# A change to a kernel

A Trainium2 kernel in raw Bass. Each change is traced through the code before it is run; then its result is given, and at the end why.

## The inputs

From the reference program:

~~~python
kernel_name = 'mk_xattn_ffn_d1_seqx_r4_bff9a6'
~~~

The reference program's inputs, by name, type and shape:

~~~text
x: float32 [8, 112, 256]
ctx_1024: float32 [8, 375, 256]
mask_Bx1xSxS2_ff0: float32 [8, 1, 112, 375]
L0_xattn_wo_w: float32 [256, 256]
L0_xattn_wo_b: float32 [256]
L0_ffn_gw: float32 [256, 32]
L0_ffn_gb: float32 [32]
L0_ffn_w1: float32 [32, 256, 128]
L0_ffn_b1: float32 [32, 128]
L0_ffn_w3: float32 [32, 256, 128]
L0_ffn_b3: float32 [32, 128]
L0_ffn_w2: float32 [32, 128, 256]
L0_ffn_b2: float32 [32, 256]
L0_ffn_sw1: float32 [256, 256]
L0_ffn_sb1: float32 [256]
L0_ffn_sw3: float32 [256, 256]
L0_ffn_sb3: float32 [256]
L0_ffn_sw2: float32 [256, 256]
L0_ffn_sb2: float32 [256]
~~~

## The kernel

This version passes the check below. Parts that the changes do not touch are left out, as marked.

~~~python
from contextlib import ExitStack
import concourse.bass as bass
from concourse import mybir
ALU = mybir.AluOpType
ACT = mybir.ActivationFunctionType
AX = mybir.AxisListType
F32 = mybir.dt.float32
F32R = mybir.dt.float32r
P = 128
BANK = 512
HEADS = 16
TOPK = 4
KEEP_GROUPS = 4
GROUPS = 8
EPS = 1e-5
BIG = 3.0e38
def xattn_moe_kernel(nc, x, ctx, mask, wo_w, wo_b, gw, gb, w1, b1, w3, b3, w2, b2,
                     sw1, sb1, sw3, sb3, sw2, sb2, out):
    B, S, D = x.shape
    SK = ctx.shape[1]
    SKE = SK + SK % 2
    KT = 3
    KP = SK // KT
    DH = D // HEADS
    DK = D // P
    E, _, INTER = w1.shape
    VC = 32
    NSH = sw1.shape[1] // INTER
    NE = E + NSH
    GE = E // GROUPS
    T = B * S
    NCH = 2
    CB = B // NCH
    CT = CB * S
    assert KP * KT == SK and INTER == P and DK == 2 and DH == 16 and NSH == 2 and CT <= BANK and B % 2 == 0
    NH = 2 * HEADS
    T_LAG, C_LAG, PV_LAG = 3, 3, 5
    RING = 8
    SR, TR = 2, 2
    PR = 4
    NKU = HEADS // 2
    NQU = 2
    NPREP = NKU + NQU
    PREP_AT = [0, 1, 2, 3, 5, 7, 9, 11, 12, 13]
    DRAIN_AT = PV_LAG - 1
    TAIL = (("turn", 2, "DVE"), ("ctxT", 4, "ACT"), ("proj", 6, "DVE"))
# ... lines 47 to 57 left out
    NAUX = len(aux_plan(False, False))
    def aux_base(i):
        return NPREP if isinstance(i, int) and i == 0 else NPREP + NAUX * i - len(TAIL)
    def aux_bank(i, j):
        return (aux_base(0 if isinstance(i, int) and i == 0 else 1) + j) % 2
# ... lines 63 to 73 left out
    def copied_by_dve(n):
        return n % 2 == 0
    def copies(n):
        d = sum(copied_by_dve(k) for k in range(n)) if n >= 0 else -sum(copied_by_dve(k) for k in range(n, 0))
        return d, n - d
    D_PAIR, A_PAIR = copies(NH)
    NSTEPS = NH + DRAIN_AT + TAIL[-1][1] + 1
    def wait(eng, s, value):
        if not isinstance(value, int) or value > 0:
            eng.wait_ge(s, value)
    scratch = nc.dram_tensor("gate_rows", (NE, T), F32, kind="Internal").ap()
    with ExitStack() as st:
        def sb(name, shape, dt=F32):
            return st.enter_context(nc.sbuf_tensor(name, shape, dt))
        def sem(name):
            return st.enter_context(nc.semaphore(name))
        ps = st.enter_context(nc.psum_tensor("ps", [P, 8, BANK], F32))
# ... lines 91 to 99 left out
        b1r = sb("b1r", [NE, P])
        b3r = sb("b3r", [NE, P])
        b1T = sb("b1T", [P, NE])
        b3T = sb("b3T", [P, NE])
# ... lines 104 to 111 left out
        const_in = sem("const_in")
# ... lines 113 to 149 left out
        def waits_apart(eng, *waits):
            values = [eng.to_reg(v) for _, v in waits]
            eng.wait_ge(ident_ok, 1)
            for (s, _), v in zip(waits, values):
                eng.wait_ge(s, v)
        PT_BANK = SR
        AUX = SR + TR
        SUM_BANK = AUX + 2
        assert SUM_BANK + 2 == 8
        def attention(block, sba):
            ctx_sb = sba("ctx_sb", [KP, 2, KT, D])
            mask_sb = sba("mask_sb", [S, 2, SK])
            KPE = KP + KP % 2
# ... lines 163 to 177 left out
            def keys_of(par):
                return ctx_sb[:, par].rearrange("p t (h c) -> p (t h) c", c=DH)
            def stack_of(par):
                return kst[0:KP, par].rearrange("p t h f c -> p (t h) f c")
            def one_of(t, b):
                return t[bass.ds(b, 1), :, :].rearrange("o a b -> (o a) b")
            @block.sync
            def _(sp):
                sp.dma_start(x_sb[:], x.rearrange("b s d -> s b d")).then_inc(x_in, 16)
                def load_context(b, par):
                    sp.dma_start(ctx_sb[:, par], one_of(ctx, b).rearrange("(t p) d -> p t d", p=KP)).then_inc(ctx_in[par], 16)
                def load_mask(b, par):
                    sp.dma_start(mask_sb[:, par], one_of(mask.rearrange("b o s k -> (b o) s k"), b)).then_inc(mask_in[par], 16)
                for b in range(2):
                    load_context(b, b)
                    load_mask(b, b)
                sp.dma_start(wo_raw[:], wo_w.rearrange("(t p) d -> p t d", p=P)).then_inc(const_in, 16)
                sp.dma_start(wob[:], wo_b.rearrange("(o d) -> o d", o=1).to_broadcast([S, D])).then_inc(const_in, 16)
                sp.dma_start(gw_sb[:], gw.rearrange("(t p) e -> p t e", p=P)).then_inc(const_in, 16)
                sp.dma_start(gb_sb[:], gb.rearrange("(o d) -> o d", o=1).to_broadcast([S, E])).then_inc(const_in, 16)
                sp.dma_start(b1r[0:E, :], b1).then_inc(const_in, 16)
                sp.dma_start(b1r[E:NE, :], sb1.rearrange("(t p) -> t p", p=P)).then_inc(const_in, 16)
                sp.dma_start(b3r[0:E, :], b3).then_inc(const_in, 16)
                sp.dma_start(b3r[E:NE, :], sb3.rearrange("(t p) -> t p", p=P)).then_inc(const_in, 16)
                sp.wait_ge(b2_zero, 1)
                sp.dma_start(b2a[0:E, :], b2).then_inc(const_in, 16)
                sp.dma_start(b2a[E:E + 1, :], sb2.rearrange("(o d) -> o d", o=1)).then_inc(const_in, 16)
                load_expert(sp, 0, w1[0], w3[0], w2[0])
                load_expert(sp, 1, w1[1], w3[1], w2[1])
                with sp.Fori(1, B // 2) as i:
                    for par in range(2):
                        sp.wait_ge(stacked, 4 * (2 * i + par - 1))
                        sp.wait_ge(values_ok, 2 * i + par - 1)
                        load_context(2 * i + par, par)
                        sp.wait_ge(masked, NH * i - HEADS * (1 - par))
                        load_mask(2 * i + par, par)
            @block.gpsimd
            def _(pool):
                pool.memset(ident[:], 0.0).then_inc(ident_zero, 1)
                pool.wait_ge(ident_zero, 1)
                pool.affine_select(out=ident[:], in_=ident[:], compare_op=ALU.not_equal, fill=1.0, base=0,
                                   pattern=[[-1, P]], channel_multiplier=1).then_inc(ident_ok, 1)
                pool.memset(b2a[:], 0.0).then_inc(b2_zero, 1)
                pool.memset(kT[:, :, :, SK:SKE].bitcast(F32), 0.0).then_inc(kT_zero, 1)
                pool.wait_ge(ident_ok, 1)
                pool.tensor_copy(identr[:], ident[:]).then_inc(identr_ok, 1)
                pool.wait_ge(identr_ok, 1)
                pool.memset(kst[96:KPE, 1].bitcast(F32), 0.0).then_inc(kst_zero[1], 1)
                pool.wait_ge(kst_zero[1], 1)
                pool.memset(vaug[:], 0.0).then_inc(values_zero, 1)
                pool.wait_ge(values_zero, 1)
                pool.memset(vaug[:, :, :, :, DH:DH + 1].rearrange("p a t h c -> p (a t h) c"), 1.0).then_inc(ones_ok, 1)
                pool.wait_ge(ones_ok, 1)
                def queries(b, par):
                    qin = q_sb[:, bass.ds(b, 1), :].rearrange("s o (h c) -> s (o h) c", c=DH)
                    waits_apart(pool, (q_ok, b + 1))
                    for f in (0, 1):
                        pool.tensor_copy(qst[:, par, :, f, :], qin).then_inc(pool_hi, 1)
                    waits_apart(pool, (pool_hi, 4 * b - 2))
                    for f in (2, 3):
                        pool.tensor_tensor(qst[:, par, :, f, :], qin, qst[:, par, :, 0, :].bitcast(F32),
                                           ALU.subtract).then_inc(stacked, 1)
                def keys_lo(par):
                    for f in (1, 3):
                        pool.tensor_tensor(stack_of(par)[:, :, f, :], keys_of(par),
                                           stack_of(par)[:, :, 0, :].bitcast(F32), ALU.subtract).then_inc(stacked, 1)
                def values(par):
                    pool.tensor_copy(vaug[:, par, :, :, 0:DH],
                                     ctx_sb[:, par].rearrange("p t (h c) -> p t h c", c=DH)).then_inc(values_ok, 1)
                pool.wait_ge(keys_hi, 4)
                pool.wait_ge(stacked, 4)
                keys_lo(1)
                queries(1, 1)
                for par in range(2):
                    values(par)
                with pool.Fori(1, B // 2) as i:
                    for par in range(2):
                        b = 2 * i + par
                        waits_apart(pool, (ctx_in[par], 16 * i + 16), (scores, HEADS * (b - 2) + 1))
                        for f in (0, 2):
                            pool.tensor_copy(stack_of(par)[:, :, f, :], keys_of(par)).then_inc(pool_hi, 1)
                        queries(b, par)
                        keys_lo(par)
                        waits_apart(pool, (pv_done, HEADS * (b - 1)))
                        values(par)
# ... lines 263 to 377 left out
            def _(act):
                for par in range(2):
                    act.wait_ge(ctx_in[par], 16)
                    act.wait_ge(kst_zero[par], 1)
                    for f in (0, 2):
                        nc.scalar.copy(stack_of(par)[:, :, f, :], keys_of(par)).then_inc(keys_hi, 1)
                        if par == 0 and f == 0:
                            act.wait_ge(var_ok, 1)
                            nc.scalar.activation(std[:, 0:2], veps[:, 0:2], ACT.Sqrt).then_inc(std_ok, 1)
                def read_prep(n, par, bank):
                    dst, src = prep_read(n, par, bank)
                    nc.scalar.copy(dst, src).then_inc(aux_by_act, 1)
                act.wait_ge(kT_zero, 1)
                for n in range(NPREP):
                    if n % 2 == 0:
                        act.wait_ge(aux_full, n + 1)
                        read_prep(n, 0, n % 2)
                act.wait_ge(var_ok, 2)
                nc.scalar.activation(std[:, 2:B], veps[:, 2:B], ACT.Sqrt).then_inc(std_ok, 1)
                act.wait_ge(bias_T, 1)
                nc.scalar.copy(b1T[:], ps[:, SUM_BANK, 0:NE]).then_inc(bias_copied, 1)
                nc.scalar.copy(b3T[:], ps[:, SUM_BANK, P:P + NE]).then_inc(bias_copied, 1)
                def pair(i, first, last):
                    plan = aux_plan(first, last)
                    j = 0
                    for n in range(NSTEPS if last else NH):
                        d = n - C_LAG
                        if (d >= 0 or not first) and d < NH and not copied_by_dve(d):
                            act.wait_ge(p_turned, NH * i + d + 1)
                            wait(act, pv_done, NH * i + d - PR + 1)
                            nc.scalar.copy(pT[:, d % PR, :], ps[0:KP, PT_BANK + d % TR, 0:KT * S]).then_inc(pT_by_act, 1)
                        if n < NH:
                            act.wait_ge(masked, NH * i + n + 1)
                            wait(act, p_turned, NH * i + n - RING + 1)
                            nc.scalar.activation(prob[:, n % RING, :], nsm[:, n % RING, :], ACT.Exp, scale=-1.0,
                                                 bias=nmax[:, n % RING:n % RING + 1]).then_inc(exped, 1)
                        for ends in (0, HEADS, NH):
                            if n == ends + DRAIN_AT and not (first and ends == 0):
                                act.wait_ge(pv_done, NH * i + ends)
                                nc.scalar.copy(sums[:], ps[:, SUM_BANK + (ends // HEADS + 1) % 2, 0:HEADS // 4 * S]).then_inc(sums_ok, 1)
                        while j < len(plan) and plan[j][0] == n:
                            _, kind, k, later, who = plan[j]
                            if who == "ACT":
                                act.wait_ge(aux_full, aux_base(i) + j + 1)
                                if kind == "prep":
                                    read_prep(k, later % 2, aux_bank(i, j))
                                else:
                                    nc.scalar.copy(attT[:].rearrange("p k s -> p (k s)"),
                                                   ps[:, AUX + aux_bank(i, j), 0:DK * S]).then_inc(aux_by_act, 1)
                            j += 1
                pair(0, True, False)
                with act.Fori(1, B // 2 - 1) as i:
                    pair(i, False, False)
                pair(B // 2 - 1, False, True)
            @block.vector
            def _(dve):
                made = {"n": 0}
                def then_wait(ins):
                    made["n"] += 1
                    ins.then_inc(dve_step, 1)
                    dve.wait_ge(dve_step, made["n"])
                def statistics(b):
                    return nc.vector.bn_stats(stats[:, b, :], x_sb[:, b, :])
                def variances(lo, hi):
                    for b in range(lo, hi):
                        ins = nc.vector.bn_aggr(mv[:, b, :], stats[:, b, :])
                    then_wait(ins)
                    nc.vector.tensor_scalar(veps[:, lo:hi], mv[:, lo:hi, 1], EPS, None, ALU.add).then_inc(var_ok, 1)
                def normalise(b):
                    nc.vector.tensor_scalar(q_sb[:, b, :], x_sb[:, b, :], mv[:, b, 0:1], rstd[:, b:b + 1],
                                            ALU.subtract, ALU.mult).then_inc(q_ok, 1)
                def read_prep(n, par, bank):
                    dst, src = prep_read(n, par, bank)
                    nc.vector.tensor_copy(dst, src).then_inc(aux_by_dve, 1)
# ... lines 452 to 487 left out
                def pair(i, first, last):
                    plan = aux_plan(first, last)
                    j = 0
                    for n in range(NSTEPS if last else NH):
# ... lines 492 to 517 left out
                        while j < len(plan) and plan[j][0] == n:
# ... lines 519 to 532 left out
                            elif kind == "proj":
# ... lines 534 to 536 left out
                                dve.wait_ge(aux_by_dve, aux_reads(i, plan, j + 1)[0])
                                nc.vector.scalar_tensor_tensor(x2b, prj[:], 0.0, xb, ALU.max, ALU.add).then_inc(x2_ok, 1)
                                dve.wait_ge(x2_ok, b + 1)
                                nc.vector.bn_stats(stats[:, bass.ds(b, 1), :].rearrange("s o d -> s (o d)"), x2b)
# ... lines 541 to 546 left out
        gate_in = [sem("gate_in0"), sem("gate_in1")]
        gate_out = sem("gate_out")
        xn_ok = sem("xn_ok")
        xT_full = sem("xT_full")
        xf_ok = sem("xf_ok")
        xhi_ok = sem("xhi_ok")
        xlo_ok = sem("xlo_ok")
        logits_ok = sem("logits_ok")
# ... lines 555 to 558 left out
        cwT_ok = sem("cwT_ok")
        const_ok = sem("const_ok")
        whi_up = sem("whi_up")
        wlo_up = sem("wlo_up")
        whi_down = sem("whi_down")
        wlo_down = sem("wlo_down")
        h1_full = sem("h1_full")
        h3_full = sem("h3_full")
        silu_ok = sem("silu_ok")
        gated = sem("gated")
        h_ok = sem("h_ok")
        hhi_ok = sem("hhi_ok")
        hlo_ok = sem("hlo_ok")
# ... lines 572 to 579 left out
        def load_expert(sp, slot, a1, a3, a2):
            sp.dma_start(wr[:, slot, 0:DK, 0:INTER], a1.rearrange("(k p) i -> p k i", p=P)).then_inc(w_in[slot], 16)
            sp.dma_start(wr[:, slot, 0:DK, INTER:D], a3.rearrange("(k p) i -> p k i", p=P)).then_inc(w_in[slot], 16)
            sp.dma_start(wr[:, slot, DK, :], a2).then_inc(w_in[slot], 16)
        def experts(block, sbe):
# ... lines 585 to 607 left out
            best = sbe("best", [S, B, 8])
            above = sbe("above", [S, B, E])
            equal = sbe("equal", [S, B, E])
            naabove = sbe("naabove", [S, B])
            prefix = sbe("prefix", [S, B, E])
            restart = sbe("restart", [S, B, E])
            restart_g = sbe("restart_g", [S, B, GROUPS])
# ... lines 615 to 623 left out
            o_sb = sbe("o_sb", [S, B, D])
            def up_ps(which, par):
                return ps[:, 2 * par + which, 0:CT]
            def y_ps(k, c):
                return ps[:, 4 + 2 * k + c, 0:CT]
            NU = 2 * NE
            NPAIR = NE // 2
            @block.sync
            def _(sp):
                def gate_row(e, slot):
                    sp.dma_start(we[:, slot, :], scratch[bass.ds(e, 1), :].to_broadcast([P, T])).then_inc(gate_in[slot], 16)
                for c in range(NCH):
                    sp.wait_ge(cwT_ok, c + 1)
                    sp.dma_start(scratch[:, c * CT:(c + 1) * CT], cwT[:, c * CT:(c + 1) * CT]).then_inc(gate_out, 16)
                sp.wait_ge(gate_out, 16 * NCH)
                gate_row(0, 0)
                gate_row(1, 1)
                def refill(e, slot, shared):
                    for q in (whi_up, wlo_up, whi_down, wlo_down):
                        sp.wait_ge(q, e - 1)
                    if shared:
                        cols = slice(slot * INTER, (slot + 1) * INTER)
                        load_expert(sp, slot, sw1[:, cols], sw3[:, cols], sw2[cols, :])
                    else:
                        load_expert(sp, slot, one(w1, e), one(w3, e), one(w2, e))
                    sp.wait_ge(gated, 2 * (e - 1))
                    gate_row(e, slot)
                def one(w, e):
                    return w[bass.ds(e, 1), :, :].rearrange("o a b -> (o a) b")
                with sp.Fori(1, NPAIR - 1) as i:
                    for slot in range(2):
                        refill(2 * i + slot, slot, False)
                for slot in range(2):
                    refill(E + slot, slot, True)
                for q in range(B // 2):
                    sp.wait_ge(out_ok, 2 * q + 2)
                    sp.dma_start(out[2 * q:2 * q + 2].rearrange("b s d -> s b d"),
                                 o_sb[:, 2 * q:2 * q + 2, :]).then_inc(out_sent, 16)
                sp.wait_ge(out_sent, 16 * (B // 2))
            @block.gpsimd
            def _(pool):
                pool.memset(restart[:], 1.0).then_inc(const_ok, 1)
                pool.memset(restart_g[:], 1.0).then_inc(const_ok, 1)
                pool.memset(cw[:], 1.0).then_inc(const_ok, 1)
                pool.wait_ge(const_ok, 3)
                pool.memset(restart[:, :, 0:1], 0.0).then_inc(const_ok, 1)
                pool.memset(restart_g[:, :, 0:1], 0.0).then_inc(const_ok, 1)
            @block.tensor
            def _(pe):
                pe.wait_ge(xn_ok, 1)
                for c in range(NCH):
                    for k in range(DK):
                        for b in range(CB):
                            ins = nc.tensor.transpose(ps[:, 2 * c + k, b * S:(b + 1) * S],
                                                      xn[:, c * CB + b, k * P:(k + 1) * P], ident[0:S, 0:S])
                        ins.then_inc(xT_full, 1)
                pe.wait_ge(xf_ok, 2 * NCH)
                for b in range(B):
                    for k in range(DK):
                        ins = nc.tensor.matmul(ps[0:S, 4, b * E:(b + 1) * E], xf[:, k, b * S:(b + 1) * S],
                                               gw_sb[:, k, :], start=(k == 0), stop=(k == DK - 1))
                ins.then_inc(logits_ok, 1)
                pe.wait_ge(xhi_ok, 2 * NCH)
                pe.wait_ge(xlo_ok, 2 * NCH)
                def up(u, e, slot, c):
                    if c == 0:
                        pe.wait_ge(whi_up, e + 1)
                        pe.wait_ge(wlo_up, e + 1)
                    par = c
                    for which, full, read in ((0, h1_full, silu_ok), (1, h3_full, h_ok)):
                        if u is not None:
                            pe.wait_ge(read, u - 1)
                        n = 0
                        cols = slice(which * INTER, (which + 1) * INTER)
                        for k in range(DK):
                            toks = slice(c * CT, (c + 1) * CT)
                            for wt, xt in ((whi, xhi), (whi, xlo), (wlo, xhi)):
                                ins = nc.tensor.matmul(up_ps(which, par), wt[:, slot, k, cols], xt[:, k, toks],
                                                       start=(n == 0), stop=(n == 3 * DK - 1))
                                n += 1
                        ins.then_inc(full, 1)
                def down(u, e, slot, c, last=False):
                    if c == 0:
                        pe.wait_ge(whi_down, e + 1)
                        pe.wait_ge(wlo_down, e + 1)
                    pe.wait_ge(hhi_ok, u + 1)
                    order = [(whi, hhi, k) for k in range(DK)] + [(wlo, hhi, k) for k in range(DK)]
                    order += [(whi, hlo, k) for k in range(DK)]
                    for n, (wt, ht, k) in enumerate(order):
                        if n == 2 * DK:
                            pe.wait_ge(hlo_ok, u + 1)
                        ins = nc.tensor.matmul(y_ps(k, c), wt[:, slot, DK, k * P:(k + 1) * P], ht[:, c, :],
                                               start=False, stop=last and n >= 2 * DK, skip_group_check=True)
                    ins.then_inc(down_done, 1)
                up(None, 0, 0, 0)
                pe.wait_ge(cw_ok, 1)
                for c in range(NCH):
                    for b in range(CB):
                        ins = nc.tensor.transpose(ps[0:NE, 2 + c, b * S:(b + 1) * S], cw[:, c * CB + b, :],
                                                  ident[0:S, 0:S])
                    ins.then_inc(cw_turned, 1)
                pe.wait_ge(cwT_ok, NCH)
                for c in range(NCH):
                    for k in range(DK):
                        nc.tensor.matmul(y_ps(k, c), b2a[:, k * P:(k + 1) * P], cwT[:, c * CT:(c + 1) * CT],
                                         start=True, stop=False, skip_group_check=True)
                up(None, 0, 0, 1)
                down(0, 0, 0, 0)
                up(2, 1, 1, 0)
                down(1, 0, 0, 1)
                up(3, 1, 1, 1)
                down(2, 1, 1, 0)
                with pe.Fori(1, NPAIR) as i:
                    up(4 * i, 2 * i, 0, 0)
                    down(4 * i - 1, 2 * i - 1, 1, 1)
# ... lines 739 to 741 left out
                    down(4 * i + 1, 2 * i, 0, 1)
                    up(4 * i + 3, 2 * i + 1, 1, 1)
                    down(4 * i + 2, 2 * i + 1, 1, 0)
                down(NU - 1, NE - 1, 1, 1, True)
                for b in range(B):
                    c = b // CB
                    if b % CB == 0:
# ... lines 749 to 755 left out
            def _(act):
                act.wait_ge(var2_ok, 1)
                nc.scalar.activation(std[:], veps[:], ACT.Sqrt).then_inc(std2_ok, 1)
                for n in range(2 * NCH):
                    c, k = n // DK, n % DK
                    act.wait_ge(xT_full, n + 1)
                    nc.scalar.copy(xf[:, k, c * CT:(c + 1) * CT], ps[:, n, 0:CT]).then_inc(xf_ok, 1)
                    nc.scalar.copy(xhi[:, k, c * CT:(c + 1) * CT], ps[:, n, 0:CT]).then_inc(xhi_ok, 1)
                def split_hi_up(e, slot, n):
                    act.wait_ge(w_in[slot], 48 * (n + 1))
                    if e is not None:
                        act.wait_ge(h3_full, 2 * e - 2)
                        act.wait_ge(wlo_up, e - 1)
                    nc.scalar.copy(whi[:, slot, 0:DK].rearrange("p k d -> p (k d)"),
                                   wr[:, slot, 0:DK].rearrange("p k d -> p (k d)")).then_inc(whi_up, 1)
                def split_hi_down(e, slot):
                    if e is not None:
                        act.wait_ge(down_done, 2 * e - 2)
                        act.wait_ge(wlo_down, e - 1)
                    nc.scalar.copy(whi[:, slot, DK], wr[:, slot, DK]).then_inc(whi_down, 1)
                for slot in range(2):
                    split_hi_up(None, slot, 0)
                    split_hi_down(None, slot)
                act.wait_ge(lmax_ok, 1)
                nc.scalar.activation(ex[:], ld[:], ACT.Exp).then_inc(probs_ok, 1)
                def silu(u, e, c):
                    waits_apart(act, (h1_full, u + 1))
                    nc.scalar.activation(sil[:, c, :], up_ps(0, c), ACT.Silu,
                                         bias=b1T[:, bass.ds(e, 1)]).then_inc(silu_ok, 1)
                def hi(u, c):
                    act.wait_ge(h_ok, u + 1)
                    nc.scalar.copy(hhi[:, c, :], hf[:, c, :]).then_inc(hhi_ok, 1)
                def pair(i, last, first=False):
                    for s in range(2):
                        e = 2 * i + s
                        for c in range(2):
                            u = 2 * e + c
                            silu(u, e, c)
                            if not (s == 0 and first) and not (last and s == 1):
                                if c == 0:
                                    split_hi_up(e + 1, 1 - s, i + s)
                                else:
                                    split_hi_down(e + 1, 1 - s)
                            hi(u, c)
                pair(0, False, True)
                with act.Fori(1, NPAIR - 1) as i:
                    pair(i, False)
                pair(NPAIR - 1, True)
                for n in range(2 * NCH):
                    c, k = n // DK, n % DK
                    if n % 2 == 0:
                        act.wait_ge(down_done, NU - 1 + c)
                        nc.scalar.copy(yT[:, k, c * CT:(c + 1) * CT], y_ps(k, c)).then_inc(y_by_act, 1)
            @block.vector
            def _(dve):
                steps = {"n": 0}
                def chained(ins):
                    steps["n"] += 1
                    ins.then_inc(gate_step, 1)
                    dve.wait_ge(gate_step, steps["n"])
                gate_step = dve_step2
                TT = nc.vector.tensor_tensor
                for b in range(B):
                    ins = nc.vector.bn_aggr(mv[:, b, :], stats[:, b, :])
                chained(ins)
                nc.vector.tensor_scalar(veps[:], mv[:, :, 1], EPS, None, ALU.add).then_inc(var2_ok, 1)
                dve.wait_ge(std2_ok, 1)
                chained(nc.vector.reciprocal(rstd[:], std[:]))
                for b in range(B):
                    ins = nc.vector.tensor_scalar(xn[:, b, :], x2[:, b, :], mv[:, b, 0:1], rstd[:, b:b + 1],
                                                  ALU.subtract, ALU.mult)
                ins.then_inc(xn_ok, 1)
                for n in range(2 * NCH):
                    c, k = n // DK, n % DK
                    toks = slice(c * CT, (c + 1) * CT)
                    dve.wait_ge(xf_ok, n + 1)
                    dve.wait_ge(xhi_ok, n + 1)
                    TT(xlo[:, k, toks], xf[:, k, toks], xhi[:, k, toks].bitcast(F32), ALU.subtract).then_inc(xlo_ok, 1)
                def split_lo(e, slot, ks, hi_made, lo_made):
                    dve.wait_ge(hi_made, e + 1)
                    TT(wlo[:, slot, ks].rearrange("p k d -> p (k d)"), wr[:, slot, ks].rearrange("p k d -> p (k d)"),
                       whi[:, slot, ks].rearrange("p k d -> p (k d)").bitcast(F32), ALU.subtract).then_inc(lo_made, 1)
                def split_lo_up(e, slot):
                    split_lo(e, slot, slice(0, DK), whi_up, wlo_up)
                def split_lo_down(e, slot):
                    split_lo(e, slot, slice(DK, DK + 1), whi_down, wlo_down)
                def over(ap, shape):
                    return ap.unsqueeze(2).to_broadcast(shape)
                for slot in range(2):
                    split_lo_up(slot, slot)
                    split_lo_down(slot, slot)
                dve.wait_ge(logits_ok, 1)
                chained(TT(lg[:], ps[0:S, 4, 0:B * E].rearrange("s (b e) -> s b e", e=E),
                           gb_sb[:].unsqueeze(1).to_broadcast([S, B, E]), ALU.add))
                chained(nc.vector.tensor_reduce(lmax[:], lg[:], AX.X, ALU.max))
                TT(ld[:], lg[:], over(lmax[:], [S, B, E]), ALU.subtract).then_inc(lmax_ok, 1)
                dve.wait_ge(probs_ok, 1)
                chained(nc.vector.tensor_reduce(esum[:], ex[:], AX.X, ALU.add))
                chained(nc.vector.reciprocal(lmax[:], esum[:]))
                chained(TT(sc[:], ex[:], over(lmax[:], [S, B, E]), ALU.mult))
                four = sc[:].rearrange("s b (g f) -> s (b g) f", f=GE)
                nc.vector.tensor_tensor(pmax[:], four[:, :, 0:2], four[:, :, 2:4], ALU.max)
                chained(TT(pmin[:], four[:, :, 0:2], four[:, :, 2:4], ALU.min))
                TT(top1[:], pmax[:, :, 0], pmax[:, :, 1], ALU.max)
                TT(lowm[:], pmax[:, :, 0], pmax[:, :, 1], ALU.min)
                chained(TT(highm[:], pmin[:, :, 0], pmin[:, :, 1], ALU.max))
                chained(TT(top2[:], lowm[:], highm[:], ALU.max))
                chained(TT(gs[:].rearrange("s b g -> s (b g)"), top1[:], top2[:], ALU.add))
                def choose(chosen, values, width, count, starts):
                    for b in range(B):
                        ins = nc.vector.max(best[:, b, :], values[:, b, :])
                    chained(ins)
                    lim = best[:, :, count - 1:count].to_broadcast([S, B, width])
                    ab, eq, pf = above[:, :, 0:width], equal[:, :, 0:width], prefix
                    if width != E:
                        ab = above[:].rearrange("s b e -> s (b e)")[:, 0:B * width].rearrange("s (b w) -> s b w", w=width)
                        eq = equal[:].rearrange("s b e -> s (b e)")[:, 0:B * width].rearrange("s (b w) -> s b w", w=width)
                    pf = prefix[:].rearrange("s b e -> s (b e)")[:, 0:B * width]
                    TT(ab, values, lim, ALU.is_gt)
                    chained(TT(eq, values, lim, ALU.is_equal))
                    nc.vector.tensor_reduce(naabove[:], ab, AX.X, ALU.add)
                    chained(nc.vector.tensor_tensor_scan(pf, starts[:].rearrange("s b w -> s (b w)"),
                                                         eq.rearrange("s b w -> s (b w)"), 0.0, ALU.mult, ALU.add))
                    pf3 = pf.rearrange("s (b w) -> s b w", w=width)
                    chained(TT(pf3, pf3, over(naabove[:], [S, B, width]), ALU.add))
                    chained(nc.vector.scalar_tensor_tensor(eq, pf3, float(count), eq, ALU.is_le, ALU.mult))
                    chained(TT(chosen, ab, eq, ALU.add))
                dve.wait_ge(const_ok, 5)
                choose(keep[:], gs[:], GROUPS, KEEP_GROUPS, restart_g)
                chained(nc.vector.tensor_scalar(keepm[:], keep[:], -1.0, None, ALU.add))
                k4 = keep[:].rearrange("s b g -> s (b g)").unsqueeze(2).to_broadcast([S, B * GROUPS, GE])
                km4 = keepm[:].rearrange("s b g -> s (b g)").unsqueeze(2).to_broadcast([S, B * GROUPS, GE])
                m4 = msc[:].rearrange("s b (g f) -> s (b g) f", f=GE)
                chained(TT(m4, four, k4, ALU.mult))
                chained(TT(m4, m4, km4, ALU.add))
                choose(sel[:], msc[:], E, TOPK, restart)
                TT(cw[:, :, 0:E], sc[:], sel[:], ALU.mult).then_inc(cw_ok, 1)
                for c in range(NCH):
                    dve.wait_ge(cw_turned, c + 1)
                    nc.vector.tensor_copy(cwT[:, c * CT:(c + 1) * CT], ps[0:NE, 2 + c, 0:CT]).then_inc(cwT_ok, 1)
                def unit_gate(u, slot, c, n):
                    dve.wait_ge(silu_ok, u + 1)
                    dve.wait_ge(gate_in[slot], 16 * (n + 1))
                    TT(tg[:, c, :], sil[:, c, :], we[:, slot, c * CT:(c + 1) * CT], ALU.mult).then_inc(gated, 1)
                def unit_h(u, e, c):
                    dve.wait_ge(h3_full, u + 1)
                    dve.wait_ge(gated, u + 1)
                    nc.vector.scalar_tensor_tensor(hf[:, c, :], up_ps(1, c), b3T[:, bass.ds(e, 1)], tg[:, c, :],
                                                   ALU.add, ALU.mult).then_inc(h_ok, 1)
                def unit_lo(u, c):
                    dve.wait_ge(hhi_ok, u + 1)
                    TT(hlo[:, c, :], hf[:, c, :], hhi[:, c, :].bitcast(F32), ALU.subtract).then_inc(hlo_ok, 1)
                def pair(i, last, first=False):
                    for s in range(2):
                        e = 2 * i + s
                        for c in range(2):
                            u = 2 * e + c
                            unit_gate(u, s, c, i)
                            unit_h(u, e, c)
                            if not (s == 0 and first) and not (last and s == 1):
                                if c == 0:
                                    split_lo_up(e + 1, 1 - s)
                                else:
                                    split_lo_down(e + 1, 1 - s)
                            unit_lo(u, c)
                pair(0, False, True)
                with dve.Fori(1, NPAIR - 1) as i:
                    pair(i, False)
                pair(NPAIR - 1, True)
                for n in range(2 * NCH):
                    c, k = n // DK, n % DK
                    if n % 2 == 1:
                        dve.wait_ge(down_done, NU - 1 + c)
                        nc.vector.tensor_copy(yT[:, k, c * CT:(c + 1) * CT], y_ps(k, c)).then_inc(y_by_dve, 1)
                for b in range(B):
                    dve.wait_ge(y_turned, 2 * (b // 2) + 2)
                    TT(o_sb[:, b, :], ps[0:S, b // 2, (b % 2) * D:(b % 2 + 1) * D], x2[:, b, :], ALU.add).then_inc(out_ok, 1)
        with ExitStack() as own:
            attention(own.enter_context(nc.Block()), lambda n, s, d=F32: own.enter_context(nc.sbuf_tensor(n, s, d)))
        with ExitStack() as own:
            experts(own.enter_context(nc.Block()), lambda n, s, d=F32: own.enter_context(nc.sbuf_tensor(n, s, d)))
_INS = ["x", "ctx_1024", "mask_Bx1xSxS2_ff0", "L0_xattn_wo_w", "L0_xattn_wo_b", "L0_ffn_gw", "L0_ffn_gb",
        "L0_ffn_w1", "L0_ffn_b1", "L0_ffn_w3", "L0_ffn_b3", "L0_ffn_w2", "L0_ffn_b2", "L0_ffn_sw1",
        "L0_ffn_sb1", "L0_ffn_sw3", "L0_ffn_sb3", "L0_ffn_sw2", "L0_ffn_sb2"]
def kernel(**inputs):
# ... lines 941 to 946 left out
    for name in _INS:
        a = _np.ascontiguousarray(inputs[name])
        arrays[f"in_{name}"] = a
        args.append(nc.dram_tensor(f"in_{name}", a.shape, _mybir.dt.from_np(a.dtype), kind="ExternalInput").ap())
    shape = inputs["x"].shape
    args.append(nc.dram_tensor("out_x", shape, _mybir.dt.float32, kind="ExternalOutput").ap())
# ... lines 953 to 956 left out
~~~

## The check

Each version is built for the chip and then run in the instruction-level simulator with its race detector on. The run must end, and the outputs must be finite and agree with the reference within bounds. A version can fail by a data race, a semaphore race, a deadlock, NaN or inf, wrong values, a read of memory that it has not written, or a refusal by the build. The simulator fills memory that was never written with NaN and refuses most reads of bytes that still belong to an earlier tile.

## Change 1, to the kernel above

~~~diff
--- before.py
+++ after.py
@@ -81,7 +81,7 @@
     def wait(eng, s, value):
         if not isinstance(value, int) or value > 0:
             eng.wait_ge(s, value)
-    scratch = nc.dram_tensor("gate_rows", (NE, T), F32, kind="Internal").ap()
+    scratch = nc.dram_tensor("gate_rows", (E, T), F32, kind="Internal").ap()
     with ExitStack() as st:
         def sb(name, shape, dt=F32):
             return st.enter_context(nc.sbuf_tensor(name, shape, dt))
@@ -195,15 +195,16 @@
                 sp.dma_start(wob[:], wo_b.rearrange("(o d) -> o d", o=1).to_broadcast([S, D])).then_inc(const_in, 16)
                 sp.dma_start(gw_sb[:], gw.rearrange("(t p) e -> p t e", p=P)).then_inc(const_in, 16)
                 sp.dma_start(gb_sb[:], gb.rearrange("(o d) -> o d", o=1).to_broadcast([S, E])).then_inc(const_in, 16)
-                sp.dma_start(b1r[0:E, :], b1).then_inc(const_in, 16)
-                sp.dma_start(b1r[E:NE, :], sb1.rearrange("(t p) -> t p", p=P)).then_inc(const_in, 16)
-                sp.dma_start(b3r[0:E, :], b3).then_inc(const_in, 16)
-                sp.dma_start(b3r[E:NE, :], sb3.rearrange("(t p) -> t p", p=P)).then_inc(const_in, 16)
+                sp.dma_start(b1r[0:NSH, :], sb1.rearrange("(t p) -> t p", p=P)).then_inc(const_in, 16)
+                sp.dma_start(b1r[NSH:NE, :], b1).then_inc(const_in, 16)
+                sp.dma_start(b3r[0:NSH, :], sb3.rearrange("(t p) -> t p", p=P)).then_inc(const_in, 16)
+                sp.dma_start(b3r[NSH:NE, :], b3).then_inc(const_in, 16)
                 sp.wait_ge(b2_zero, 1)
                 sp.dma_start(b2a[0:E, :], b2).then_inc(const_in, 16)
                 sp.dma_start(b2a[E:E + 1, :], sb2.rearrange("(o d) -> o d", o=1)).then_inc(const_in, 16)
-                load_expert(sp, 0, w1[0], w3[0], w2[0])
-                load_expert(sp, 1, w1[1], w3[1], w2[1])
+                for slot in range(2):
+                    cols = slice(slot * INTER, (slot + 1) * INTER)
+                    load_expert(sp, slot, sw1[:, cols], sw3[:, cols], sw2[cols, :])
                 with sp.Fori(1, B // 2) as i:
                     for par in range(2):
                         sp.wait_ge(stacked, 4 * (2 * i + par - 1))
@@ -548,7 +549,8 @@
         gate_out = sem("gate_out")
         xn_ok = sem("xn_ok")
         xT_full = sem("xT_full")
-        xf_ok = sem("xf_ok")
+        xf_by_act = sem("xf_by_act")
+        xf_by_dve = sem("xf_by_dve")
         xhi_ok = sem("xhi_ok")
         xlo_ok = sem("xlo_ok")
         logits_ok = sem("logits_ok")
@@ -632,29 +634,27 @@
             def _(sp):
                 def gate_row(e, slot):
                     sp.dma_start(we[:, slot, :], scratch[bass.ds(e, 1), :].to_broadcast([P, T])).then_inc(gate_in[slot], 16)
+                def weights(place, slot):
+                    for q in (whi_up, wlo_up, whi_down, wlo_down):
+                        sp.wait_ge(q, place - 1)
+                    e = place - NSH
+                    load_expert(sp, slot, one(w1, e), one(w3, e), one(w2, e))
+                def one(w, e):
+                    return w[bass.ds(e, 1), :, :].rearrange("o a b -> (o a) b")
+                for slot in range(2):
+                    weights(NSH + slot, slot)
                 for c in range(NCH):
                     sp.wait_ge(cwT_ok, c + 1)
-                    sp.dma_start(scratch[:, c * CT:(c + 1) * CT], cwT[:, c * CT:(c + 1) * CT]).then_inc(gate_out, 16)
+                    sp.dma_start(scratch[:, c * CT:(c + 1) * CT], cwT[0:E, c * CT:(c + 1) * CT]).then_inc(gate_out, 16)
                 sp.wait_ge(gate_out, 16 * NCH)
                 gate_row(0, 0)
                 gate_row(1, 1)
-                def refill(e, slot, shared):
-                    for q in (whi_up, wlo_up, whi_down, wlo_down):
-                        sp.wait_ge(q, e - 1)
-                    if shared:
-                        cols = slice(slot * INTER, (slot + 1) * INTER)
-                        load_expert(sp, slot, sw1[:, cols], sw3[:, cols], sw2[cols, :])
-                    else:
-                        load_expert(sp, slot, one(w1, e), one(w3, e), one(w2, e))
-                    sp.wait_ge(gated, 2 * (e - 1))
-                    gate_row(e, slot)
-                def one(w, e):
-                    return w[bass.ds(e, 1), :, :].rearrange("o a b -> (o a) b")
-                with sp.Fori(1, NPAIR - 1) as i:
+                with sp.Fori(2, NPAIR) as i:
                     for slot in range(2):
-                        refill(2 * i + slot, slot, False)
-                for slot in range(2):
-                    refill(E + slot, slot, True)
+                        place = 2 * i + slot
+                        weights(place, slot)
+                        sp.wait_ge(gated, 2 * (place - 3))
+                        gate_row(place - NSH, slot)
                 for q in range(B // 2):
                     sp.wait_ge(out_ok, 2 * q + 2)
                     sp.dma_start(out[2 * q:2 * q + 2].rearrange("b s d -> s b d"),
@@ -670,15 +670,17 @@
                 pool.memset(restart_g[:, :, 0:1], 0.0).then_inc(const_ok, 1)
             @block.tensor
             def _(pe):
-                pe.wait_ge(xn_ok, 1)
                 for c in range(NCH):
+                    pe.wait_ge(xn_ok, c + 1)
                     for k in range(DK):
                         for b in range(CB):
                             ins = nc.tensor.transpose(ps[:, 2 * c + k, b * S:(b + 1) * S],
                                                       xn[:, c * CB + b, k * P:(k + 1) * P], ident[0:S, 0:S])
                         ins.then_inc(xT_full, 1)
-                pe.wait_ge(xf_ok, 2 * NCH)
                 for b in range(B):
+                    if b % CB == 0:
+                        pe.wait_ge(xf_by_act, b // CB + 1)
+                        pe.wait_ge(xf_by_dve, b // CB + 1)
                     for k in range(DK):
                         ins = nc.tensor.matmul(ps[0:S, 4, b * E:(b + 1) * E], xf[:, k, b * S:(b + 1) * S],
                                                gw_sb[:, k, :], start=(k == 0), stop=(k == DK - 1))
@@ -702,7 +704,7 @@
                                                        start=(n == 0), stop=(n == 3 * DK - 1))
                                 n += 1
                         ins.then_inc(full, 1)
-                def down(u, e, slot, c, last=False):
+                def down(u, e, slot, c, first=False, last=False):
                     if c == 0:
                         pe.wait_ge(whi_down, e + 1)
                         pe.wait_ge(wlo_down, e + 1)
@@ -713,26 +715,28 @@
                         if n == 2 * DK:
                             pe.wait_ge(hlo_ok, u + 1)
                         ins = nc.tensor.matmul(y_ps(k, c), wt[:, slot, DK, k * P:(k + 1) * P], ht[:, c, :],
-                                               start=False, stop=last and n >= 2 * DK, skip_group_check=True)
+                                               start=first and n < DK, stop=last and n >= 2 * DK, skip_group_check=True)
                     ins.then_inc(down_done, 1)
                 up(None, 0, 0, 0)
+                up(None, 0, 0, 1)
+                down(0, 0, 0, 0, first=True)
+                up(2, 1, 1, 0)
+                down(1, 0, 0, 1, first=True)
+                up(3, 1, 1, 1)
+                down(2, 1, 1, 0)
                 pe.wait_ge(cw_ok, 1)
+                pe.wait_ge(silu_ok, 3)
+                pe.wait_ge(h_ok, 3)
                 for c in range(NCH):
                     for b in range(CB):
-                        ins = nc.tensor.transpose(ps[0:NE, 2 + c, b * S:(b + 1) * S], cw[:, c * CB + b, :],
+                        ins = nc.tensor.transpose(ps[0:NE, c, b * S:(b + 1) * S], cw[:, c * CB + b, :],
                                                   ident[0:S, 0:S])
                     ins.then_inc(cw_turned, 1)
-                pe.wait_ge(cwT_ok, NCH)
                 for c in range(NCH):
+                    pe.wait_ge(cwT_ok, c + 1)
                     for k in range(DK):
                         nc.tensor.matmul(y_ps(k, c), b2a[:, k * P:(k + 1) * P], cwT[:, c * CT:(c + 1) * CT],
-                                         start=True, stop=False, skip_group_check=True)
-                up(None, 0, 0, 1)
-                down(0, 0, 0, 0)
-                up(2, 1, 1, 0)
-                down(1, 0, 0, 1)
-                up(3, 1, 1, 1)
-                down(2, 1, 1, 0)
+                                         start=False, stop=False, skip_group_check=True)
                 with pe.Fori(1, NPAIR) as i:
                     up(4 * i, 2 * i, 0, 0)
                     down(4 * i - 1, 2 * i - 1, 1, 1)
@@ -742,7 +746,7 @@
                     down(4 * i + 1, 2 * i, 0, 1)
                     up(4 * i + 3, 2 * i + 1, 1, 1)
                     down(4 * i + 2, 2 * i + 1, 1, 0)
-                down(NU - 1, NE - 1, 1, 1, True)
+                down(NU - 1, NE - 1, 1, 1, last=True)
                 for b in range(B):
                     c = b // CB
                     if b % CB == 0:
@@ -756,10 +760,12 @@
             def _(act):
                 act.wait_ge(var2_ok, 1)
                 nc.scalar.activation(std[:], veps[:], ACT.Sqrt).then_inc(std2_ok, 1)
+                for c in range(NCH):
+                    act.wait_ge(xT_full, DK * c + 1)
+                    nc.scalar.copy(xf[:, 0, c * CT:(c + 1) * CT], ps[:, DK * c, 0:CT]).then_inc(xf_by_act, 1)
                 for n in range(2 * NCH):
                     c, k = n // DK, n % DK
                     act.wait_ge(xT_full, n + 1)
-                    nc.scalar.copy(xf[:, k, c * CT:(c + 1) * CT], ps[:, n, 0:CT]).then_inc(xf_ok, 1)
                     nc.scalar.copy(xhi[:, k, c * CT:(c + 1) * CT], ps[:, n, 0:CT]).then_inc(xhi_ok, 1)
                 def split_hi_up(e, slot, n):
                     act.wait_ge(w_in[slot], 48 * (n + 1))
@@ -824,11 +830,15 @@
                 for b in range(B):
                     ins = nc.vector.tensor_scalar(xn[:, b, :], x2[:, b, :], mv[:, b, 0:1], rstd[:, b:b + 1],
                                                   ALU.subtract, ALU.mult)
-                ins.then_inc(xn_ok, 1)
+                    if b % CB == CB - 1:
+                        ins.then_inc(xn_ok, 1)
+                for c in range(NCH):
+                    dve.wait_ge(xT_full, DK * c + 2)
+                    nc.vector.tensor_copy(xf[:, 1, c * CT:(c + 1) * CT], ps[:, DK * c + 1, 0:CT]).then_inc(xf_by_dve, 1)
                 for n in range(2 * NCH):
                     c, k = n // DK, n % DK
                     toks = slice(c * CT, (c + 1) * CT)
-                    dve.wait_ge(xf_ok, n + 1)
+                    dve.wait_ge(xf_by_act if k == 0 else xf_by_dve, c + 1)
                     dve.wait_ge(xhi_ok, n + 1)
                     TT(xlo[:, k, toks], xf[:, k, toks], xhi[:, k, toks].bitcast(F32), ALU.subtract).then_inc(xlo_ok, 1)
                 def split_lo(e, slot, ks, hi_made, lo_made):
@@ -844,6 +854,21 @@
                 for slot in range(2):
                     split_lo_up(slot, slot)
                     split_lo_down(slot, slot)
+                def unit_gate(u, slot, c, i):
+                    dve.wait_ge(silu_ok, u + 1)
+                    dve.wait_ge(gate_in[slot], 16 * i)
+                    TT(tg[:, c, :], sil[:, c, :], we[:, slot, c * CT:(c + 1) * CT], ALU.mult).then_inc(gated, 1)
+                def unit_h(u, e, c, shared=False):
+                    dve.wait_ge(h3_full, u + 1)
+                    if shared:
+                        dve.wait_ge(silu_ok, u + 1)
+                    else:
+                        dve.wait_ge(gated, u + 1 - 2 * NSH)
+                    nc.vector.scalar_tensor_tensor(hf[:, c, :], up_ps(1, c), b3T[:, bass.ds(e, 1)],
+                                                   (sil if shared else tg)[:, c, :], ALU.add, ALU.mult).then_inc(h_ok, 1)
+                def unit_lo(u, c):
+                    dve.wait_ge(hhi_ok, u + 1)
+                    TT(hlo[:, c, :], hf[:, c, :], hhi[:, c, :].bitcast(F32), ALU.subtract).then_inc(hlo_ok, 1)
                 dve.wait_ge(logits_ok, 1)
                 chained(TT(lg[:], ps[0:S, 4, 0:B * E].rearrange("s (b e) -> s b e", e=E),
                            gb_sb[:].unsqueeze(1).to_broadcast([S, B, E]), ALU.add))
@@ -853,6 +878,7 @@
                 chained(nc.vector.tensor_reduce(esum[:], ex[:], AX.X, ALU.add))
                 chained(nc.vector.reciprocal(lmax[:], esum[:]))
                 chained(TT(sc[:], ex[:], over(lmax[:], [S, B, E]), ALU.mult))
+                unit_h(0, 0, 0, True)
                 four = sc[:].rearrange("s b (g f) -> s (b g) f", f=GE)
                 nc.vector.tensor_tensor(pmax[:], four[:, :, 0:2], four[:, :, 2:4], ALU.max)
                 chained(TT(pmin[:], four[:, :, 0:2], four[:, :, 2:4], ALU.min))
@@ -861,6 +887,7 @@
                 chained(TT(highm[:], pmin[:, :, 0], pmin[:, :, 1], ALU.max))
                 chained(TT(top2[:], lowm[:], highm[:], ALU.max))
                 chained(TT(gs[:].rearrange("s b g -> s (b g)"), top1[:], top2[:], ALU.add))
+                unit_lo(0, 0)
                 def choose(chosen, values, width, count, starts):
                     for b in range(B):
                         ins = nc.vector.max(best[:, b, :], values[:, b, :])
@@ -881,44 +908,39 @@
                     chained(nc.vector.scalar_tensor_tensor(eq, pf3, float(count), eq, ALU.is_le, ALU.mult))
                     chained(TT(chosen, ab, eq, ALU.add))
                 dve.wait_ge(const_ok, 5)
+                unit_h(1, 0, 1, True)
                 choose(keep[:], gs[:], GROUPS, KEEP_GROUPS, restart_g)
+                unit_lo(1, 1)
                 chained(nc.vector.tensor_scalar(keepm[:], keep[:], -1.0, None, ALU.add))
                 k4 = keep[:].rearrange("s b g -> s (b g)").unsqueeze(2).to_broadcast([S, B * GROUPS, GE])
                 km4 = keepm[:].rearrange("s b g -> s (b g)").unsqueeze(2).to_broadcast([S, B * GROUPS, GE])
                 m4 = msc[:].rearrange("s b (g f) -> s (b g) f", f=GE)
                 chained(TT(m4, four, k4, ALU.mult))
                 chained(TT(m4, m4, km4, ALU.add))
+                unit_h(2, 1, 0, True)
                 choose(sel[:], msc[:], E, TOPK, restart)
                 TT(cw[:, :, 0:E], sc[:], sel[:], ALU.mult).then_inc(cw_ok, 1)
+                split_lo_up(2, 0)
+                unit_lo(2, 0)
+                unit_h(3, 1, 1, True)
                 for c in range(NCH):
                     dve.wait_ge(cw_turned, c + 1)
-                    nc.vector.tensor_copy(cwT[:, c * CT:(c + 1) * CT], ps[0:NE, 2 + c, 0:CT]).then_inc(cwT_ok, 1)
-                def unit_gate(u, slot, c, n):
-                    dve.wait_ge(silu_ok, u + 1)
-                    dve.wait_ge(gate_in[slot], 16 * (n + 1))
-                    TT(tg[:, c, :], sil[:, c, :], we[:, slot, c * CT:(c + 1) * CT], ALU.mult).then_inc(gated, 1)
-                def unit_h(u, e, c):
-                    dve.wait_ge(h3_full, u + 1)
-                    dve.wait_ge(gated, u + 1)
-                    nc.vector.scalar_tensor_tensor(hf[:, c, :], up_ps(1, c), b3T[:, bass.ds(e, 1)], tg[:, c, :],
-                                                   ALU.add, ALU.mult).then_inc(h_ok, 1)
-                def unit_lo(u, c):
-                    dve.wait_ge(hhi_ok, u + 1)
-                    TT(hlo[:, c, :], hf[:, c, :], hhi[:, c, :].bitcast(F32), ALU.subtract).then_inc(hlo_ok, 1)
-                def pair(i, last, first=False):
+                    nc.vector.tensor_copy(cwT[:, c * CT:(c + 1) * CT], ps[0:NE, c, 0:CT]).then_inc(cwT_ok, 1)
+                split_lo_down(2, 0)
+                unit_lo(3, 1)
+                def pair(i, last):
                     for s in range(2):
                         e = 2 * i + s
                         for c in range(2):
                             u = 2 * e + c
                             unit_gate(u, s, c, i)
                             unit_h(u, e, c)
-                            if not (s == 0 and first) and not (last and s == 1):
+                            if not (last and s == 1):
                                 if c == 0:
                                     split_lo_up(e + 1, 1 - s)
                                 else:
                                     split_lo_down(e + 1, 1 - s)
                             unit_lo(u, c)
-                pair(0, False, True)
                 with dve.Fori(1, NPAIR - 1) as i:
                     pair(i, False)
                 pair(NPAIR - 1, True)
~~~

### Trace

1. The hunks, in order.
   - `scratch` shrinks to `(E, T)`.
   - `b1r`/`b3r` take the shared rows first. The attention block preloads shared weights into slots 0 and 1.
   - `xf_ok` becomes `xf_by_act` and `xf_by_dve`.
   - Sync: `weights(place, slot)`, `cwT[0:E]` stored, `Fori(2, NPAIR)`, gate rows at `place - NSH`.
   - PE: `xn_ok` per chunk, xf waits per chunk, `down(first=)`, five calls moved ahead of the gate transposes. Those now use banks 0 and 1, and the `b2a` matmuls use `start=False`.
   - ACT: copies xf k=0 only, ahead of the xhi copies.
   - DVE: copies xf k=1. Units 0 to 3 are woven into the routing without `tg`, and `pair` starts at 1.

2. Row order. `four[:, :, 2:4]` beside 0:2 points to GE=4, so E=32, NE=34, NPAIR=17, NU=68. `b1T[:, ds(e,1)]` uses the place: places 0 and 1 are shared and 2..33 are experts 0..31, matching `b1r[NSH:NE]`. `b2a` stays in expert order with sb2 at row E. `cw` is still 0:E gates and ones after them, so that product is consistent. Scratch rows read are 0, 1, then place-2 = 2..31, all below 32 and all written by the store.

3. Weight counts. `w_in[0]` has 48 from attention, 96 after `weights(2,0)`, and so on.
   - ACT's `split_hi_up(e + 1, 1 - s, i + s)` at i=0, s=1 is place 2, slot 0, and waits for 96.
   - A middle trip, i=8, s=0, is place 17, slot 1, waiting 48*9: preload plus places 3..17 odd = 9 loads.
   - The last, place 33, is slot 1 and waits 48*17, and 17 loads exist.
   - `weights(2,0)` waits all four split semaphores >= 1, so place 0's raw bytes have been consumed. The refill issues only after the 48 wait was met, because `whi_up` follows it.

4. Gate rows. `unit_gate` waits `16 * i`: i=1 needs `gate_row(0,0)`, and i=16 needs 256 = the first row plus trips 2..16. For place 4 sync waits `gated >= 2`, which is units 4 and 5, the readers of `we` slot 0. For place 33 it waits 60, place 31's second unit. `unit_h` waits `gated >= u+1-4`: u=4 gives 1 and u=67 gives 64, and `gated` ends at 64.

5. Does the woven start deadlock?
   - PE runs up0 and up1; down0 needs `hhi_ok`, `hlo_ok` >= 1. DVE supplies `unit_h(0)` after `sc` and `unit_lo(0,0)` after `gs`, with ACT's `hi(0)` between.
   - up2 needs silu and h >= 1. down1 needs `unit_lo(1,1)`, after the first `choose`. `unit_h(1)` needs silu 2, and ACT reaches it after `hi(0)`.
   - `unit_h(2)` needs h3_full 3 from up2, which depends only on down0.
   - `split_lo_up(2,0)` needs `whi_up` 3: ACT does it after silu(2), wanting w_in 96, h3_full 2 and wlo_up 1.
   - `unit_lo(2,0)` needs hhi 3. `unit_h(3)` needs up3, behind down1. Then down2 finds hlo 3, and the transposes find `cw_ok`.
   - `split_lo_down(2,0)` needs `down_done >= 2`, given by down1. `unit_lo(3,1)` closes. Sync's early `weights(3,1)` needs counts of 2, all made before the routing. No cycle appears.

6. Banks of y against logits. Logits sit in bank 4, and `down(0, first=True)` restarts bank 4. It waits `hhi_ok >= 1`, behind `h_ok` 1, which DVE raises after `lg` was read and its chained wait met. This is ordered.

7. Accumulation. In `down` the first two entries are (whi,hhi,0) and (whi,hhi,1), so n<2 starts `y_ps(0,c)` and `y_ps(1,c)` once each: banks 4 and 6 for u=0, 5 and 7 for u=1. The Trainium skill's PSUM page says the first matmul clears the bank's bits and later ones without the flag add. down2 and the `b2a` matmuls then add over the same CT columns. Each bank gets exactly one start.

8. Gate transposes in banks 0 and 1. The last content there is unit 2. The waits `silu_ok >= 3` and `h_ok >= 3` cover ACT's read of bank 0 and DVE's of bank 1. The next writer is up(4), after PE waited `cwT_ok >= 2`. While DVE copies bank 0, PE may write bank 1, a different bank. up3 in banks 2 and 3 has its own readers and no transposes.

9. Reuse of `sil`, `hf`, `hhi`, `hlo`. silu(2) overwrites `sil[:,0]`, now read by `unit_h(0)`: ACT's own `hi(0)` waited `h_ok >= 1`. silu(3) follows `hi(1)`, with h_ok 2; silu(4) follows `hi(2)`. In later trips `hi(u-2)` waits for `unit_h(u-2)`, itself behind the gate read. `hf[:,0]` is rewritten by `unit_h(2)` after `unit_lo(0,0)` waited hhi 1. `hhi[:,0]` by hi(2) and `hlo[:,0]` by unit_lo(2,0) come after h3_full 3, which PE raises after down0. The c=1 half has down1 before up3 likewise. `wlo` slot 0 is rewritten after `whi_up` 3, behind h3_full 2; its down part after down_done 2.

10. xf. `xT_full` waits of 1 and 3 (ACT) and 2 and 4 (DVE) name banks 0, 2, 1, 3. PE's c=1 transposes touch banks 2 and 3, not the ones being read. `xn_ok` rises after batches CB-1 and B-1. Logits wait both semaphores at each chunk. Up's first write of banks 0..3 is behind `xhi_ok >= 4` and both xf counts of 2.

11. Can DVE's xf read of bank 1 meet ACT's xhi read of bank 1? Nothing by semaphore orders them, and the Trainium skill's PSUM page counts even two reads on one bank as a collision in the same cycle. On the timeline, DVE starts bank 1 at xT_full 2, while ACT first waits xT_full 3, copies bank 2, then bank 0, then bank 1. For bank 3, DVE starts at count 4 unless its bank 1 copy or the xn work is late, and that work precedes count 3. ACT has bank 2, then xhi 0, 1, 2 ahead of xhi 3. The reads are therefore several copies apart, and neither changes data. This stays a residual risk, not a certain fault.

12. Legality. New DVE operands are one PSUM input, `b3T` and SBUF `sil`, the same form as with `tg`. DMA destinations starting at partition 2 are plain. `const_in` still totals the same ten transfers. `one` and `load_expert` are bound before they are called. The `aux_plan`, `prep_read` and `unit` code left out is not touched.

13. Weighing: no wait was found short, and the start flags, place offsets and counts agree on first, middle and last trips. The riskiest new access is the gate transpose into banks 0 and 1, closed by `pe.wait_ge(h_ok, 3)` with `pe.wait_ge(silu_ok, 3)`. The read pair of step 11 is the main doubt. The forecast is a pass.

Verdict before the run: it passes the check (chance of passing: 80 in 100).

### Result

The version failed with a data race.

~~~text
PsumBankConflict: PSUM bank conflict (core 0): Activation READ(ps) and the earlier DVE READ(ps) both use PSUM bank 1, partitions 0-31, and nothing orders them: the earlier instruction is DVE instruction #455 and engine Activation is only synchronized with DVE instructions through #454.
Prior Instruction I-4281 : DVE TensorCopy wait:S[xT_full]>=2 out=[dt.float32@xf_set+896:[[1792, 128], [1, 448]]] in=[dt.float32@ps_set+512:[[4096, 128], [1, 448]]]  update:S[xf_by_dve]++1
Current Instruction I-4089 : ACT TensorCopy wait:S[xT_full]>=2 out=[dt.float32r@xhi_set+896:[[1792, 128], [1, 448]]] in=[dt.float32@ps_set+512:[[4096, 128], [1, 448]]]  update:S[xhi_ok]++1
~~~

## Trying a fix

Step 11 found it: DVE #455, I-4281, copies bank 1 into `xf`, while Activation, I-4089, copies it into `xhi`, synchronized only through #454. Bank 3 has the same slip. ACT must wait for `xf_by_dve` before each `k == 1` copy; making DVE wait would delay the logits' input.

~~~diff
--- before.py
+++ after.py
@@ -767,4 +767,6 @@
                     c, k = n // DK, n % DK
                     act.wait_ge(xT_full, n + 1)
+                    if k == 1:
+                        act.wait_ge(xf_by_dve, c + 1)
                     nc.scalar.copy(xhi[:, k, c * CT:(c + 1) * CT], ps[:, n, 0:CT]).then_inc(xhi_ok, 1)
                 def split_hi_up(e, slot, n):
~~~

Counts 1 and 2 of `xf_by_dve` mark the completed DVE reads of banks 1 and 3, so both ACT reads now follow them. DVE makes these copies after `xT_full` alone, before any wait on `xhi_ok`, so no cycle forms. Banks 0 and 2 are read only by ACT there. The later waits for gate transposes and reused buffers hold on recount; a hidden fault in the woven units is the remaining risk. Chance of passing: 87 in 100.

The patched version passed the check.

The pass confirms that `act.wait_ge(xf_by_dve, c + 1)` orders both pairs of reads and brings no deadlock; the patched version was not run on a chip. It cures the fault, adding only the order that the two readers lacked. It gives up the overlap of ACT's `k == 1` copies with DVE's, and in ACT's queue the n = 2 copy also stands behind the first wait. The bank 3 wait was not tested alone.

## Why change 1 failed

The rule is in the message: two engines that use one PSUM bank in the same 32-partition quadrant need an order, reads included. The Trainium skill's PSUM page agrees: such reads at once raise `PSUM_COLLISION` and mostly return wrong data. Before the change, ACT made both copies in one queue and DVE read only SBUF there. A chip is harmed only if the copies overlap, which the queue order makes unlikely but does not exclude.

The trace in hindsight. Step 11 reached the exact pair and wrote "Nothing by semaphore orders them". It then set it aside because the reads are "several copies apart, and neither changes data".

The first reason is a timeline, which is not an order. The second is no defence, since the PSUM page cited in that same step counts read against read as a collision and says that colliding reads mostly return wrong data.

The printed code showed the gap. `xf_by_dve` was awaited only by `pe` and by DVE itself, never by `act`.

Step 13's "no wait was found short" contradicts step 11, and it names the gate transpose as the riskiest access although waits close that one.

Step 1 miscounts the PE calls moved ahead of the gate transposes: there are six, `up` of units 1, 2 and 3 and `down` of units 0, 1 and 2, not five. This slip has no bearing on the fault. The place offsets, weight counts, gate counts and start flags of steps 2, 3, 4 and 7 recount correctly.

To carry over. When a change moves one of two PSUM accesses to a bank to another engine, look for semaphore waits that order the two engines wherever they share a 32-partition quadrant. With only a shared producer wait between two readers, the check reports a bank conflict however far apart a timeline puts them; on a chip they collide only if they overlap in time.
